# A change to a kernel

A Trainium2 kernel in raw Bass. Each change is traced through the code before it is run; then its result is given, and at the end why.

## The inputs

From the reference program:

~~~python
kernel_name = 'mk_decoder_preln_d2_seqx_r8_8fcdd1'
~~~

The reference program's inputs, by name, type and shape:

~~~text
x: float32 [2, 256, 512]
ctx_4096: float32 [2, 512, 512]
L0_xattn_x1_scale: float32 [1]
L0_xattn_x1_zp: float32 [1]
L0_xattn_x2_scale: float32 [1]
L0_xattn_x2_zp: float32 [1]
L0_ffn_w_gate: float32 [1376, 512]
L0_ffn_w_up: float32 [1376, 512]
L0_ffn_w_down: float32 [512, 1376]
L1_attn_freqs_cos: float32 [1, 64]
L1_attn_freqs_sin: float32 [1, 64]
L1_attn_wq: float32 [4096, 512]
L1_attn_wk: float32 [1024, 512]
L1_attn_wv: float32 [1024, 512]
L1_attn_wo: float32 [512, 4096]
L1_attn_k_cache: float32 [128, 32, 8, 128]
L1_attn_v_cache: float32 [128, 32, 8, 128]
L1_attn_block_idx: int32 [16]
L1_xattn_Wq: float32 [1536, 512]
L1_xattn_Wk: float32 [384, 512]
L1_xattn_Wv: float32 [384, 512]
L1_xattn_Wo: float32 [512, 1536]
L1_ffn_gate_w: float32 [512, 8]
L1_ffn_expert_w: float32 [8, 512, 512]
~~~

## The kernel

This version passes the check below. Parts that the changes do not touch are left out, as marked.

~~~python
from contextlib import ExitStack
import numpy as np
import concourse.bass as bass
from concourse import mybir
F32, BF16, U32, I32 = mybir.dt.float32, mybir.dt.bfloat16, mybir.dt.uint32, mybir.dt.int32
F8, FR = mybir.dt.float8e4, mybir.dt.float32r
ALU, ACT, AX = mybir.AluOpType, mybir.ActivationFunctionType, mybir.AxisListType
P = 128
B, S, D = 2, 256, 512
TOK = B * S
RT = TOK // P
KT = D // P
CTX = 512
TOPK = int(np.log(D))
LAGS = TOPK - 1
HALF = D // 2 + 1
MX = 32
INTER = 1376
IT = -(-INTER // P)
IP = IT * P
ROUND = 1.5 * 2.0 ** 23
EXPONENT = 0x7F800000
TINY = 2.0 ** -100
HD1, NH1, KV1 = 128, 32, 8
BLK, NSEL = 32, 16
HD2, NH2, KV2 = 96, 16, 4
GH = 4
KEYS = 768
KK = KEYS // P
NEXP = 8
UNITS = GH * RT
Q_UNITS = {5: (0, 0, KT), 8: (1, 0, KT), 11: (2, 0, KT), 14: (3, 0, KT // 2), 15: (3, KT // 2, KT)}
V_UNITS = {6: (0, 0, 3), 7: (0, 3, 6), 9: (1, 0, 3), 10: (1, 3, 6), 12: (2, 0, 3), 13: (2, 3, 6)}
NEW_V_UNITS = {0: 2, 1: 3}
Q_OUT = {6: 0, 9: 1, 12: 2}
V_OUT = {8: 0, 11: 1, 14: 2}
def decoder_kernel(nc, x, ctx, ctx_t, qscale, wgu, wd, dft, idft, nyq, freqs, wq1, wk1, wv1, wo1,
                   kcache, vcache, block_idx, wq2, wk2, wv2, wo2, gate_w, expert_w, out):
    es = ExitStack()
    with es:
        def sb(name, shape, dt=F32):
            return es.enter_context(nc.sbuf_tensor(name, shape, dt))
        def sem(name):
            return es.enter_context(nc.semaphore(name))
        X = sb("X", [P, RT, D])
        h_base = nc.sbuf_base
        H = sb("H", [P, RT, D])
        ht_base = nc.sbuf_base
        HT = sb("HT", [P, KT, TOK])
# ... lines 50 to 94 left out
        ARENA = 140480
        base = nc.sbuf_base
        arena = sb("arena", [P, ARENA // 4])
        def parts_at(name, address, n, rows=P):
            return nc.alloc_sbuf_tensor_at(name, [rows, n], FR, offset=address)[:, :].bitcast(F32)
        def at(offset, n, dt=F32):
            size = 2 if dt == BF16 else 1 if dt == F8 else 4
            v = arena[:, offset // 4:offset // 4 + -(-n * size // 4)]
            return v if dt == F32 else v.bitcast(dt)
        def at2(offset, n):
            return arena2[:, offset // 4:offset // 4 + n]
        EKSIZE, EVSIZE = KV2 * B * KEYS, B * KK * KV2 * HD2
        EK0 = at2(0, EKSIZE)[0:HD2].rearrange("p (h b t) -> p h b t", h=KV2, b=B)
        EV0 = at2(EKSIZE * 4, EVSIZE).rearrange("p (b k c) -> p b k c", b=B, k=KK)
        EK = at(0, EKSIZE)[0:HD2].rearrange("p (h b t) -> p h b t", h=KV2, b=B)
        EV = at(EKSIZE * 4, EVSIZE).rearrange("p (b k c) -> p b k c", b=B, k=KK)
        EKH = parts_at("EKH", base2, EKSIZE, HD2).rearrange("p (h b t) -> p h b t", h=KV2, b=B)
        KCH = parts_at("KCH", base2, 4096).rearrange("p (b g t) -> p b g t", b=NSEL, g=KV1)
        KNH = parts_at("KNH", base2 + 16384, 2048).rearrange("p (g t) -> p g t", g=KV1)
        WQH = parts_at("WQH", base2 + 24576, 2048).rearrange("p (j k c) -> p j k c", j=GH, k=KT)
        WOH = parts_at("WOH", base2 + 32768, 2048).rearrange("p (j o) -> p j o", j=GH)
        QTMP = at2(40960, 512)
        dft_sb = at(0, 2048).rearrange("p (k m f) -> p k m f", k=KT, m=KT)
        idft_sb = at(8192, 2 * HALF).rearrange("p (i l) -> p i l", i=2)
        nyq_sb = at(10304, HALF)
        SQ = at(11520, 2048).rearrange("p (m t) -> p m t", m=KT)
        CR = at(19712, 1024).rearrange("p (i l) -> p i l", i=2)
        G = at(23808, LAGS * D).rearrange("p (i f) -> p i f", i=LAGS)
        KC = at(0, 4096).rearrange("p (b g t) -> p b g t", b=NSEL, g=KV1)
        VC = at(16384, 4096).rearrange("p (t c) -> p t c", t=NSEL * BLK // P)
        KN = at(32768, 2048).rearrange("p (g t) -> p g t", g=KV1)
        VN = at(40960, 2048).rearrange("p (t c) -> p t c", t=S // P)
        EXW = at(0, 4096).rearrange("p (s k o) -> p s k o", s=2, k=KT)
        EXWL = parts_at("EXWL", base, 4096).rearrange("p (s k o) -> p s k o", s=2, k=KT)
        EXWH = parts_at("EXWH", base + 16384, 4096).rearrange("p (s k o) -> p s k o", s=2, k=KT)
        PR = at(49152, 4 * KEYS).rearrange("p (i k) -> p i k", i=4)
        PT = at(61440, 2 * KK * TOK).rearrange("p (i k t) -> p i k t", i=2, k=KK)
        WK1 = at(49152, 4096).rearrange("p (k c) -> p k c", k=KT)
        WV1 = [half.rearrange("p (k c) -> p k c", k=KT // 2) for half in (at(73728, 2048), at2(32768, 2048))]
        WK2 = at(49152, KT * KV2 * HD2).rearrange("p (k c) -> p k c", k=KT)
        WV2 = at(73728, KT * KV2 * HD2).rearrange("p (k c) -> p k c", k=KT)
        WN2 = HT[:].rearrange("p k t -> p (k t)")[:, 0:IP]
        blk2 = EV0[:, 0, CTX // P:KK, :].rearrange("p k c -> p (k c)")\
            [:, 0:4 * (IP // MX)].rearrange("p (i b) -> p i b", i=4)
        blkinvs = (blkinv[:], blk2[:, 0], blk2[:, 1])
        blkscales = (blkscale[:], blk2[:, 2], blk2[:, 3])
        WX = at(49152, 2 * IP).rearrange("p (i n) -> p i n", i=2)
        WN = at(60416, IP)
        WM = at(66048, IP)
        WQ8 = at(71680, 2 * IP, BF16).rearrange("p (i n) -> p i n", i=2)
        CTXT = at(77312, 2048).rearrange("p (k t) -> p k t", k=KT)
        CQ = at(86016, 4096, BF16).rearrange("p (b k f) -> p b k f", b=B, k=KT)
        EWK = at(94208, KT * KV2 * HD2).rearrange("p (k c) -> p k c", k=KT)
        EWV = at(100352, KT * KV2 * HD2).rearrange("p (k c) -> p k c", k=KT)
        CN = at(34048, 1024).rearrange("p (k f) -> p k f", k=2)
        HQT = at(34048, 2048, BF16).rearrange("p (k t) -> p k t", k=KT)
        CSD = at(38144, 1024).rearrange("p (b f) -> p b f", b=B)
        SG = at(38144, IP)
        I8 = at(43776, IP, F8)
        IQ = at(45184, IP, BF16)
        HQ = at(94208, 2048, BF16).rearrange("p (r f) -> p r f", r=RT)
        IQT = at(98304, IP, BF16).rearrange("p (k t) -> p k t", k=IT)
        H8 = at(101120, D, F8)
        WGU = at(106688, KT * 2 * IP, BF16).rearrange("p (k c) -> p k c", k=KT)
        WD = at(106688 + KT * 2 * IP * 2, IT * D, BF16).rearrange("p (k o) -> p k o", k=IT)
        WQ = at(86016, 2048).rearrange("p (j k c) -> p j k c", j=GH, k=KT)
        WO = at(94208, 2048).rearrange("p (j o) -> p j o", j=GH)
        QTH = parts_at("QTH", base + 102400, 2048).rearrange("p (j t) -> p j t", j=GH)
        OTH = parts_at("OTH", base + 110592, 2048).rearrange("p (j t) -> p j t", j=GH)
        VS = at(118784, B * KK * HD2)
        HTH = parts_at("HTH", base + 123392, 2048).rearrange("p (k t) -> p k t", k=KT)
        QT = at(131584, 2048).rearrange("p (j t) -> p j t", j=GH)
        KCL = parts_at("KCL", base, 4096).rearrange("p (b g t) -> p b g t", b=NSEL, g=KV1)
        KNL = parts_at("KNL", base + 32768, 2048).rearrange("p (g t) -> p g t", g=KV1)
        EKL = parts_at("EKL", base, EKSIZE, HD2).rearrange("p (h b t) -> p h b t", h=KV2, b=B)
        WQL = parts_at("WQL", base + 86016, 2048).rearrange("p (j k c) -> p j k c", j=GH, k=KT)
        WOL = parts_at("WOL", base + 94208, 2048).rearrange("p (j o) -> p j o", j=GH)
        QTL = parts_at("QTL", base + 131584, 2048).rearrange("p (j t) -> p j t", j=GH)
        HTL = parts_at("HTL", h_base, 2048).rearrange("p (k t) -> p k t", k=KT)
        OTL = parts_at("OTL", ht_base, 2048).rearrange("p (j t) -> p j t", j=GH)
        VS1 = VS[:, 0:KK * HD1].rearrange("p (k c) -> p k c", k=KK)
        VS2 = VS.rearrange("p (b k c) -> p b k c", b=B, k=KK)
        PS = es.enter_context(nc.psum_tensor("PS", [P, 8, 512], F32))
        def bank(n):
            return PS[:, n, :]
        def bankb(n):
            return PS[:, n, :].bitcast(BF16)
        SC = [PS[:, 0:2, :].rearrange("p a n -> p (a n)"), PS[:, 2:4, :].rearrange("p a n -> p (a n)")]
        B_PT, B_OT, B_MISC = (4, 5), 6, 7
        V_BANKS = (6, 7, 6, 7)
        LAST_BANKS = (7, 0, 1, 2)
        names = """x_in qs_in dft_in freqs_in gw_in bidx_in ctxn_in ctxt_in ew_in wx_in0 wx_in1 kc_in vc_in
            scales_ready wn_ready wq_rounded
            ek_in ev_in spilled kch_ready kcl_ready w_hi w_ready ht_hi ht_lo q_raw q_hi ot_hi exw_hi exw_ready
            wkv_in wo_in exw_in0 exw_in1 h2_out out_done
            consts ident rowbase_done iota_done pool_chain dve_chain
            ln_stats ln_centred ln_squared_d ln_squared_p ln_var ln_rstd h_ready ht_psum ht_act ht_dve
            dft_psum sq_ready power_ready corr_psum tap_diff tap_exp off_ready tap_added
            qs_ready cn_used cq_ready csum_psum csum_used q1_ready at_psum at_ready b_psum b_used
            wx_used wq8_ready wt_psum wt_ev ectx_psum ectx_ev
            hq_ready hqt_psum hqt_ready gu_psum tanh_ready up_used sg_free iq_ready iqt_psum iqt_ready
            down_psum down_used
            q_psum q_cos q_ready vn_psum vn_ev vs_ready
            sc_ready nmax_ready exp_done rsum_ready pn_ready pt_psum pt_ev_a pt_ev_d ot_psum ot_ev
            y_psum y_added
            lg_psum lg_diff lg_exp me_psum me_added""".split()
        s = {n: sem(n) for n in names}
        wq_in = [sem(f"wq_in{j}") for j in range(GH)]
        tap_in = [sem(f"tap_in{j}") for j in range(LAGS)]
        h2 = nc.dram_tensor("h2", (TOK, 2 * D), F32, kind="Internal").ap()
        ek_dram = nc.dram_tensor("ek_dram", (HD2, KV2 * B, CTX), F32, kind="Internal").ap()
        ev_dram = nc.dram_tensor("ev_dram", (P, B, CTX // P * KV2 * HD2), F32, kind="Internal").ap()
        h2_flat = h2.rearrange("a (b o) -> (a b) o", o=1)
        NCH = IT
        CHUNKS = [2 * D] * NCH + [IP] * (D // P)
        SHARED = 4
        CONTEXT_AT = {0: (0, 1), 1: (2, 3), 2: (4, 5), 3: (6, 7), 5: (8, 9), 6: (10, 11), 7: (12, 13), 8: (14, 15)}
        KPAIRS = KV1 // 2
        def q_weights(G, j):
            if isinstance(G, int) and G in (0, KV1):
                return 2 * GH * G + j + 1
            return 2 * GH * G - GH + j + 1
        def o_weights(g, last):
            return 2 * GH * g + (2 if last else 3) * GH
        WQ_SPLIT = {0: 0, 3: 1, 6: 2, 9: 3}
        WO_SPLIT = {10: 0, 11: 1, 12: 2, 13: 3}
        def fr(ap):
            return ap.bitcast(FR)
        def blocks(ap, n):
            return ap.rearrange("p (b e) -> p b e", e=MX)
        def spread(ap, nb):
            return ap[:, 0:nb].unsqueeze(2).broadcast_to([P, nb, MX])
        block = es.enter_context(nc.Block())
        @block.sync
        def _(sp):
            sp.dma_start(X[:], x.rearrange("(r p) f -> p r f", p=P)).then_inc(s["x_in"], 16)
            sp.dma_start(qs[:], qscale.partition_broadcast(P)).then_inc(s["qs_in"], 16)
            sp.dma_start(dft_sb, dft).then_inc(s["dft_in"], 16)
            def load_chunk(c):
                if c >= 2 + SHARED:
                    sp.wait_ge(s["wn_ready"], c - 1 - SHARED)
                elif c >= 2:
                    sp.wait_ge(s["wx_used"], c - 1)
                dst = WX[:, c % 2, 0:CHUNKS[c]]
                if c < NCH:
                    src = wgu[c * 2 * P:(c + 1) * 2 * P, :].rearrange("(t p) f -> p t f", p=P)
                    dst = dst.rearrange("p (t f) -> p t f", t=2)
                else:
                    src = wd[(c - NCH) * P:(c - NCH + 1) * P, :]
                sp.dma_start(dst, src).then_inc(s[f"wx_in{c % 2}"], 16)
            load_chunk(0)
            load_chunk(1)
            sp.dma_start(CN, ctx[0, 0:2 * P, :].rearrange("(k p) f -> p k f", p=P)).then_inc(s["ctxn_in"], 16)
            sp.dma_start(CTXT, ctx_t[0].rearrange("(k p) t -> p k t", p=P)).then_inc(s["ctxt_in"], 16)
            sp.dma_start(EWK, wk2).then_inc(s["ew_in"], 16)
            sp.dma_start(EWV, wv2).then_inc(s["ew_in"], 16)
            sp.dma_start(idft_sb, idft).then_inc(s["dft_in"], 16)
            sp.dma_start(nyq_sb[0:1, :], nyq).then_inc(s["dft_in"], 16)
            sp.dma_start(cs[:], freqs).then_inc(s["freqs_in"], 16)
            sp.dma_start(gw[:], gate_w).then_inc(s["gw_in"], 16)
            sp.dma_start(bidx[:], block_idx).then_inc(s["bidx_in"], 16)
            sp.wait_ge(s["h_ready"], RT)
            for c in range(2):
                sp.dma_start(h2[:, c * D:(c + 1) * D].rearrange("(r p) f -> p r f", p=P), H[:])\
                  .then_inc(s["h2_out"], 16)
            for n in range(1, 4):
                load_chunk(n + 1)
                sp.wait_ge(s["cn_used"], n)
                sp.dma_start(CN, ctx[n // 2, (n % 2) * 2 * P:(n % 2 + 1) * 2 * P, :]
                             .rearrange("(k p) f -> p k f", p=P)).then_inc(s["ctxn_in"], 16)
            load_chunk(5)
            sp.wait_ge(s["ectx_psum"], 8)
            sp.dma_start(CTXT, ctx_t[1].rearrange("(k p) t -> p k t", p=P)).then_inc(s["ctxt_in"], 16)
            for c in range(6, len(CHUNKS)):
                load_chunk(c)
            sp.wait_ge(s["ectx_ev"], 16)
            sp.dma_start(ek_dram, EK0[:, :, :, 0:CTX].rearrange("p h b t -> p (h b) t")).then_inc(s["spilled"], 16)
            sp.dma_start(ev_dram, EV0[:, :, 0:CTX // P, :].rearrange("p b k c -> p b (k c)")).then_inc(s["spilled"], 16)
            sp.wait_ge(s["bidx_in"], 16)
            sp.wait_ge(s["tap_added"], RT * (LAGS + 1))
            for q in range(P // BLK):
                with sp.Fori(0, NSEL * BLK // P) as t:
                    blk = sp.value_load(bidx[0:1, bass.ds(t * (P // BLK) + q, 1)], min_val=0, max_val=127)
                    sp.dma_start(KC[:, bass.ds(t * (P // BLK) + q, 1), :, :].rearrange("p a g t -> p (a g t)"),
                                 kcache[bass.ds(blk, 1)].rearrange("a p c -> p (a c)")).then_inc(s["kc_in"], 16)
                    sp.dma_start(VC[BLK * q:BLK * (q + 1), bass.ds(t, 1), :].rearrange("p a c -> p (a c)"),
                                 vcache[bass.ds(blk, 1)].rearrange("a p c -> p (a c)")).then_inc(s["vc_in"], 16)
            sp.wait_ge(s["wt_psum"], NCH + 2 * (D // P))
            sp.wait_ge(s["ectx_psum"], 16)
            sp.dma_start(WK1, wk1).then_inc(s["wkv_in"], 16)
            sp.wait_ge(s["spilled"], 32)
            for i in range(2):
                sp.dma_start(WV1[i], wv1[:, i * (KT // 2):(i + 1) * (KT // 2), :]).then_inc(s["wkv_in"], 16)
            def load_wq(w, j, group):
                sp.dma_start(WQ[:, j, :, 0:w.shape[4]],
                             w[bass.ds(group, 1), j]
                             .rearrange("a p k c -> p (a k) c")).then_inc(wq_in[j], 16)
            def load_wo(w, group):
                sp.dma_start(WO[0:w.shape[1]],
                             w[bass.ds(group, 1)].rearrange("a p j o -> p (a j) o")).then_inc(s["wo_in"], 16)
            def attention_loads(wq, wo, groups, g0):
                load_wo(wo, 0)
                for j in range(GH):
                    sp.wait_ge(s["q_psum"], KPAIRS + GH * g0 + j + 1)
                    load_wq(wq, j, 1)
                with sp.Fori(0, groups - 2) as g:
                    for j in range(GH):
                        sp.wait_ge(s["q_psum"], KPAIRS + GH * g0 + GH * (g + 1) + j + 1)
                        load_wq(wq, j, g + 2)
                    sp.wait_ge(s["y_psum"], RT * g0 + RT * (g + 1))
                    load_wo(wo, g + 1)
                sp.wait_ge(s["y_psum"], RT * (g0 + groups - 1))
                load_wo(wo, groups - 1)
            sp.wait_ge(s["b_psum"], RT)
            for j in range(GH):
                load_wq(wq1, j, 0)
            sp.wait_ge(s["down_used"], RT)
            attention_loads(wq1, wo1, KV1, 0)
# ... lines 313 to 337 left out
        def _(pool):
# ... lines 339 to 350 left out
            def layer_norm(stage):
                if stage < 3:
                    for r in range(2, RT):
                        pool.wait_ge(s["ln_centred"], RT * stage + 2 * r - 3)
                        pool.tensor_tensor(H[:, r, :], H[:, r, :], H[:, r, :], ALU.mult).then_inc(s["ln_squared_p"], 1)
                pool.wait_ge(s["ln_var"], stage + 1)
                pool.tensor_tensor(rstd[:], var_eps[:], minus_half[:], ALU.pow).then_inc(s["ln_rstd"], 1)
# ... lines 358 to 370 left out
            def gather(r, k):
                if r:
                    pool.wait_ge(s["tap_added"], (LAGS + 1) * (r - 1) + k + 2)
                pool.indirect_dma_start(G[:, k, :], None, h2_flat,
                                        bass.IndirectOffsetOnAxis(ap=tapoff[:, r, k:k + 1], axis=0))\
                    .then_inc(tap_in[k], 16)
            def normalised(c):
                n, nb = CHUNKS[c], CHUNKS[c] // MX
                pool.wait_ge(s["scales_ready"], c - SHARED + 1)
                pool.tensor_tensor(blocks((WN, WN2)[c % 2][:, 0:n], n), blocks(WX[:, c % 2, 0:n], n),
                                   spread(blkinvs[c % 3], nb), ALU.mult).then_inc(s["wn_ready"], 1)
            def scaled(c):
                n, nb = CHUNKS[c], CHUNKS[c] // MX
                q = WQ8[:, c % 2, 0:n]
                pool.wait_ge(s["wq_rounded"], c - SHARED + 1)
                pool.tensor_tensor(blocks(q, n), blocks(q, n), spread(blkscales[c % 3], nb), ALU.mult)\
                    .then_inc(s["wq8_ready"], 1)
            for k in range(LAGS):
                gather(0, k)
            normalised(SHARED)
            for c in range(SHARED, len(CHUNKS)):
                if c + 1 < len(CHUNKS):
                    normalised(c + 1)
# ... lines 394 to 397 left out
            def weight_lo(n, lo, raw, hi):
                pool.wait_ge(s["w_hi"], n)
                pool.tensor_tensor(fr(lo), raw, hi, ALU.subtract).then_inc(s["w_ready"], 1)
# ... lines 401 to 434 left out
            def values1(g, half):
                o, v = ((VS1[:, 0:4, :], VC), (VS1[:, 4:6, :], VN))[half]
                pool.tensor_copy(o, v[:, :, bass.ds(g * HD1, HD1)]).then_inc(s["vs_ready"], 1)
            def values2(g, b):
                pool.tensor_copy(VS2[:, b], EV[:, b, :, bass.ds(g * HD2, HD2)]).then_inc(s["vs_ready"], 1)
# ... lines 440 to 449 left out
        def _(act):
            def transposed(i):
                for k in (0, 2):
                    act.wait_ge(s["ht_psum"], KT * i + k + 1)
                    act.activation(HT[:, k, :], bank(k), ACT.Copy).then_inc(s["ht_act"], 1)
                if i:
                    for k in range(KT):
                        act.wait_ge(s["ht_act"], 2 * i + k // 2 + 1)
                        if k % 2:
                            act.wait_ge(s["ht_dve"], 2 * i + k // 2 + 1)
                        act.activation(fr(HTH[:, k, :]), HT[:, k, :], ACT.Copy).then_inc(s["ht_hi"], 1)
            def weight_hi(raw, hi):
                act.activation(fr(hi), raw, ACT.Copy).then_inc(s["w_hi"], 1)
            def context_step(n):
                act.wait_ge(s["ectx_psum"], n + 1)
                b, m = divmod(n, 8)
                if m < 4:
                    o, i = EK0[:, m, b, 0:CTX], bank(6 + n % 2)[0:HD2, :]
                else:
                    o, i = EV0[:, b, m - 4, :], bank(6 + n % 2)[:, 0:KV2 * HD2]
                act.activation(o, i, ACT.Copy).then_inc(s["ectx_ev"], 1)
            def weight_step(w):
                act.wait_ge(s["wt_psum"], w + 1)
                if w < NCH:
                    act.activation(WGU[:, :, w * 2 * P:(w + 1) * 2 * P],
                                   bankb(4 + w % 2).rearrange("p (k c) -> p k c", k=KT), ACT.Copy)\
                       .then_inc(s["wt_ev"], 1)
                else:
                    d, part = divmod(w - NCH, 2)
                    k0, k1 = (0, 8) if part == 0 else (8, IT)
                    act.activation(WD[:, k0:k1, d * P:(d + 1) * P],
                                   bankb(4 + w % 2)[:, 0:(k1 - k0) * P].rearrange("p (k c) -> p k c", c=P),
                                   ACT.Copy).then_inc(s["wt_ev"], 1)
# ... lines 483 to 493 left out
            def quantised_out(r, bk, psum, ready):
                act.wait_ge(s[psum], r + 1)
                act.activation(HQT[:, :, r * P:(r + 1) * P], bankb(bk)[:, 0:D].rearrange("p (k c) -> p k c", k=KT),
                               ACT.Copy).then_inc(s[ready], 1)
# ... lines 498 to 500 left out
            def gate_tanh(r):
                act.wait_ge(s["gu_psum"], r + 1)
                if r:
                    act.wait_ge(s["sg_free"], r)
                act.activation(SG, PS[:, 0:3, :].rearrange("p a n -> p (a n)")[:, 0:IP], ACT.Tanh, scale=0.5)\
                   .then_inc(s["tanh_ready"], 1)
            def inner_transposed(r):
                for part, (k0, k1) in enumerate(((0, 8), (8, IT))):
                    act.wait_ge(s["iqt_psum"], 2 * r + part + 1)
                    act.activation(IQT[:, k0:k1, :],
                                   bankb(6)[:, 0:(k1 - k0) * P].rearrange("p (k c) -> p k c", c=P),
                                   ACT.Copy).then_inc(s["iqt_ready"], 1)
# ... lines 513 to 525 left out
            def rope_cos(n, table):
                act.wait_ge(s["q_psum"], n + 1)
                act.wait_ge(s["q_ready"], n)
                act.activation(QTMP, bank(B_MISC), ACT.Copy, scale=table[:, 0:1]).then_inc(s["q_cos"], 1)
            def attention(first, groups, rotated, hd, new_values_out):
                def queries_out(G, j):
                    n = KPAIRS + GH * G + j
                    if rotated:
                        rope_cos(n, rope_q)
                    else:
                        act.wait_ge(s["q_psum"], n + 1)
                        act.activation(QT[0:hd, j, :], bank(B_MISC)[0:hd, :], ACT.Copy,
                                       scale=float(hd) ** -0.5).then_inc(s["q_raw"], 1)
                def head_out(G, j):
                    act.wait_ge(s["ot_psum"], GH * G + j + 1)
                    act.activation(fr(OTH[0:hd, j, :]), bank(B_OT)[0:hd, :], ACT.Copy).then_inc(s["ot_hi"], 1)
                def exps(U, slot, pair):
                    act.wait_ge(s["nmax_ready"], U + 1)
                    act.activation(PR[:, slot, :], SC[pair][:, 0:KEYS], ACT.Exp, bias=nmax[:, slot:slot + 1],
                                   accum_out=psum_exp[:, slot:slot + 1]).then_inc(s["exp_done"], 1)
                def group(g, tail, last):
                    for u in range(UNITS):
                        U = UNITS * g + u
# ... lines 549 to 588 left out
            def new_values_out1(n):
                act.wait_ge(s["vn_psum"], n + 1)
                act.activation(VN[:, n // 2, (n % 2) * 512:(n % 2 + 1) * 512], bank(V_BANKS[n]), ACT.Copy)\
                   .then_inc(s["vn_ev"], 1)
# ... lines 593 to 609 left out
            def new_values_out2(r):
                act.wait_ge(s["vn_psum"], 8 + r + 1)
                act.activation(EV[:, r // 2, 4 + r % 2, :], bank(V_BANKS[r])[:, 0:KV2 * HD2], ACT.Copy)\
                   .then_inc(s["vn_ev"], 1)
# ... lines 614 to 620 left out
            def expert_hi(i, e):
                act.wait_ge(s[f"exw_in{e}"], 16 * (i + 1))
                act.activation(fr(EXWH[:, e]), EXW[:, e], ACT.Copy).then_inc(s["exw_hi"], 1)
# ... lines 624 to 627 left out
        def _(dve):
            chain = [0]
            def step(ins):
                chain[0] += 1
                ins.then_inc(s["dve_chain"], 1)
                dve.wait_ge(s["dve_chain"], chain[0])
            def layer_norm(stage):
                if stage < 3:
                    def summed(out):
                        step(dve.tensor_reduce(parts2[:], parts[:].rearrange("p r (b e) -> p r b e", e=8),
                                               AX.X, ALU.add))
                        step(dve.tensor_reduce(out, parts2[:], AX.X, ALU.add))
# ... lines 640 to 672 left out
            def transposed(i):
                for k in (1, 3):
                    dve.wait_ge(s["ht_psum"], KT * i + k + 1)
                    dve.tensor_copy(HT[:, k, :], bank(k)).then_inc(s["ht_dve"], 1)
                if i:
                    for k in range(KT):
                        dve.wait_ge(s["ht_hi"], KT * (i - 1) + k + 1)
                        dve.tensor_tensor(fr(HTL[:, k, :]), HT[:, k, :], HTH[:, k, :], ALU.subtract)\
                           .then_inc(s["ht_lo"], 1)
            def block_scale(src, n, up, down, blkinv=blkinv, blkscale=blkscale, last=None):
                nb = n // MX
                step(dve.tensor_reduce(blkamax[:, 0:nb], blocks(src, n), AX.X, ALU.max, apply_absolute_value=True))
                a = blkamax[:, 0:nb].bitcast(U32)
                step(dve.tensor_scalar(a, a, EXPONENT, None, ALU.bitwise_and))
                step(dve.tensor_scalar(blkscale[:, 0:nb], blkamax[:, 0:nb], TINY, down, ALU.max, ALU.mult))
                if last:
                    dve.reciprocal(blkinv[:, 0:nb], blkscale[:, 0:nb]).then_inc(last, 1)
                    return
                step(dve.reciprocal(blkinv[:, 0:nb], blkscale[:, 0:nb]))
                if up != 1.0:
                    step(dve.tensor_scalar(blkinv[:, 0:nb], blkinv[:, 0:nb], up, None, ALU.mult))
            def weight_chunk(c):
                n = CHUNKS[c]
                nb = n // MX
                w, nn, mm, q = WX[:, c % 2, 0:n], WN[:, 0:n], WM[:, 0:n], WQ8[:, c % 2, 0:n]
                dve.wait_ge(s[f"wx_in{c % 2}"], 16 * (c // 2 + 1))
                block_scale(w, n, 1.0, 0.25)
                chain[0] += 1
                dve.tensor_tensor(blocks(nn, n), blocks(w, n), spread(blkinv, nb), ALU.mult)\
                   .then_inc(s["dve_chain"], 1)
                dve.wait_ge(s["dve_chain"], chain[0])
                step(dve.tensor_scalar(mm.bitcast(U32), nn.bitcast(U32), EXPONENT, None, ALU.bitwise_and))
                dve.sem_inc(s["wx_used"], 1)
                step(dve.tensor_scalar(mm, mm, 1.0, ROUND / 2, ALU.max, ALU.mult))
                step(dve.tensor_tensor(nn, nn, mm, ALU.add))
                if c >= 2:
                    dve.wait_ge(s["wt_psum"], c - 1 if c - 2 < NCH else NCH + 2 * (c - 2 - NCH) + 2)
                step(dve.tensor_tensor(q, nn, mm, ALU.subtract))
                step(dve.tensor_scalar(q, q, 6.0, -6.0, ALU.min, ALU.max))
                dve.tensor_tensor(blocks(q, n), blocks(q, n), spread(blkscale, nb), ALU.mult)\
                   .then_inc(s["wq8_ready"], 1)
            def chunk_scales(c):
                dve.wait_ge(s[f"wx_in{c % 2}"], 16 * (c // 2 + 1))
                if c >= SHARED + 3:
                    dve.wait_ge(s["wq8_ready"], c - 2)
                block_scale(WX[:, c % 2, 0:CHUNKS[c]], CHUNKS[c], 1.0, 0.25, blkinvs[c % 3], blkscales[c % 3],
                            s["scales_ready"])
            def chunk_rounded(c):
                n = CHUNKS[c]
                nn, mm, q = (WN, WN2)[c % 2][:, 0:n], WM[:, 0:n], WQ8[:, c % 2, 0:n]
                dve.wait_ge(s["wn_ready"], c - SHARED + 1)
                step(dve.tensor_scalar(mm.bitcast(U32), nn.bitcast(U32), EXPONENT, None, ALU.bitwise_and))
                step(dve.tensor_scalar(mm, mm, 1.0, ROUND / 2, ALU.max, ALU.mult))
                step(dve.tensor_tensor(nn, nn, mm, ALU.add))
                dve.wait_ge(s["wt_psum"], c - 1 if c - 2 < NCH else NCH + 2 * (c - 2 - NCH) + 2)
                step(dve.tensor_tensor(q, nn, mm, ALU.subtract))
                dve.tensor_scalar(q, q, 6.0, -6.0, ALU.min, ALU.max).then_inc(s["wq_rounded"], 1)
            def act_quant(dst, src, n, q8):
                nb = n // MX
                block_scale(src, n, 1.0, 16.0)
                step(dve.tensor_tensor(blocks(src, n), blocks(src, n), spread(blkinv, nb), ALU.mult))
                step(dve.tensor_scalar(q8, src, 7.5 / 64, -7.5 / 64, ALU.min, ALU.max, saturate=False))
                return dve.tensor_tensor(blocks(dst, n), blocks(q8, n), spread(blkscale, nb), ALU.mult)
            dve.wait_ge(s["x_in"], 16)
            layer_norm(0)
            dve.wait_ge(s["qs_in"], 16)
            dve.reciprocal(inv_s[:], qs[:].rearrange("p (i c) -> p c i", c=2)[:, 0, :]).then_inc(s["qs_ready"], 1)
            step(dve.tensor_tensor(s12[:], qs[:, 0:1], qs[:, 2:3], ALU.mult))
            step(dve.tensor_scalar(dz[:], qs[:].rearrange("p (i c) -> p c i", c=2)[:, 1, :], -1.0, 128.0,
                                   ALU.mult, ALU.add))
            step(dve.tensor_scalar(dzs[:], dz[:], s12[:, 0:1], None, ALU.mult))
            step(dve.tensor_scalar(dconst[:], dzs[:, 0:1], dz[:, 1:2], float(D), ALU.mult, ALU.mult))
            transposed(0)
            dve.wait_ge(s["freqs_in"], 16)
            dve.tensor_copy(rope_k[:, 0:1], cs[:, 0:1])
            dve.tensor_copy(rope_k[0:64, 1:2], cs[0:64, 1:2])
            step(dve.tensor_scalar(rope_k[64:128, 1:2], cs[64:128, 1:2], -1.0, None, ALU.mult))
            step(dve.tensor_scalar(rope_q[:], rope_k[:], float(HD1) ** -0.5, None, ALU.mult))
            dve.wait_ge(s["iota_done"], 1)
            step(dve.tensor_copy(iota8[:], iota8i[:]))
            weight_chunk(0)
            weight_chunk(1)
            dve.wait_ge(s["sq_ready"], KT)
            for i in range(2):
                dve.tensor_tensor(SQ[:, i, :], SQ[:, i, :], SQ[:, i + 2, :], ALU.add).then_inc(s["power_ready"], 1)
            weight_chunk(2)
            for r in range(RT):
                dve.wait_ge(s["corr_psum"], r + 1)
                c = CR[:, r % 2, :]
                dve.tensor_copy(c[:, 1:HALF], bank(r)[:, 1:HALF])
                dve.tensor_copy(c[:, HALF:D], bank(r)[:, HALF - 2:0:-1])
                dve.tensor_copy(tapv[:, r, LAGS:TOPK], bank(r)[:, 0:1])
                step(dve.memset(c[:, 0:1], -3.0e38))
                step(dve.max(top8[:, r, :], c))
                step(dve.max_index(top_at[:, r, :], top8[:, r, :], c))
                step(dve.tensor_copy(tapv[:, r, 0:LAGS], top8[:, r, 0:LAGS]))
            dve.wait_ge(s["rowbase_done"], 1)
            step(dve.tensor_scalar(rowbase[:], rowbase[:], 2.0 * D, None, ALU.mult))
            dve.tensor_tensor(tapoff[:], top_at[:, :, 0:LAGS],
                              rowbase[:].unsqueeze(2).broadcast_to([P, RT, LAGS]), ALU.add)\
               .then_inc(s["off_ready"], 1)
            step(dve.tensor_reduce(tapm[:], tapv[:], AX.X, ALU.max))
            dve.tensor_tensor(tapv[:], tapv[:], tapm[:].unsqueeze(2).broadcast_to([P, RT, TOPK]), ALU.subtract)\
               .then_inc(s["tap_diff"], 1)
            weight_chunk(3)
            dve.wait_ge(s["tap_exp"], 1)
            step(dve.tensor_reduce(tapm[:], tapw[:], AX.X, ALU.add))
            step(dve.reciprocal(tapm[:], tapm[:]))
            step(dve.tensor_tensor(tapw[:], tapw[:], tapm[:].unsqueeze(2).broadcast_to([P, RT, TOPK]), ALU.mult))
            chunk_scales(SHARED)
            for c in range(SHARED, len(CHUNKS)):
                if c + 1 < len(CHUNKS):
                    chunk_scales(c + 1)
                chunk_rounded(c)
            n = 0
            for r in range(RT):
                for k in range(-1, LAGS):
                    if k >= 0:
                        dve.wait_ge(tap_in[k], 16 * (r + 1))
                    src = H[:, r, :] if k < 0 else G[:, k, :]
                    w = tapw[:, r, TOPK - 1:TOPK] if k < 0 else tapw[:, r, k:k + 1]
                    dve.scalar_tensor_tensor(X[:, r, :], src, w, X[:, r, :], ALU.mult, ALU.add)\
                       .then_inc(s["tap_added"], 1)
                    n += 1
                    dve.wait_ge(s["tap_added"], n)
            layer_norm(1)
            for b in range(B):
                dve.wait_ge(s["csum_psum"], b + 1)
                dve.tensor_scalar(CSD[:, b, :], bank(4 + b), dzs[:, 0:1], None, ALU.mult).then_inc(s["csum_used"], 1)
            dve.wait_ge(s["h_ready"], 2 * RT)
            for r in range(RT):
                h = H[:, r, :]
                step(dve.tensor_scalar(h, h, inv_s[:, 0:1], qs[:, 1:2], ALU.mult, ALU.add))
                step(dve.tensor_scalar(h, h, 0.0, 255.0, ALU.max, ALU.min))
                dve.tensor_scalar(HQ[:, r, :], h, ROUND, -(ROUND + 128.0), ALU.add, ALU.add)\
                   .then_inc(s["q1_ready"], 1)
            for r in range(RT):
                dve.wait_ge(s["q1_ready"], r + 1)
                ins = dve.tensor_reduce(rowsum[:, r:r + 1], HQ[:, r, :], AX.X, ALU.add)
            step(ins)
            step(dve.tensor_scalar(rowsum[:], rowsum[:], dzs[:, 1:2], dconst[:, 0:1], ALU.mult, ALU.add))
            for r in range(RT):
                dve.wait_ge(s["b_psum"], r + 1)
                step(dve.scalar_tensor_tensor(H[:, r, :], bank(4 + r), s12[:, 0:1], CSD[:, r // 2, :],
                                              ALU.mult, ALU.add))
                dve.scalar_tensor_tensor(X[:, r, :], H[:, r, :], rowsum[:, r:r + 1], X[:, r, :],
                                         ALU.add, ALU.add).then_inc(s["b_used"], 1)
            dve.wait_ge(s["b_used"], RT)
            layer_norm(2)
            dve.wait_ge(s["h_ready"], 3 * RT)
            for r in range(RT):
                act_quant(HQ[:, r, :], H[:, r, :], D, H8).then_inc(s["hq_ready"], 1)
                dve.wait_ge(s["hq_ready"], r + 1)
            def down_added(r):
                dve.wait_ge(s["down_psum"], r + 1)
                dve.tensor_tensor(X[:, r, :], X[:, r, :], bank(7), ALU.add).then_inc(s["down_used"], 1)
                dve.wait_ge(s["down_used"], r + 1)
                dve.bn_stats(stats[:, r, :], X[:, r, :]).then_inc(s["ln_stats"], 1)
            for r in range(RT):
                dve.wait_ge(s["tanh_ready"], r + 1)
                step(dve.scalar_tensor_tensor(SG, SG, 1.0, PS[:, 0:3, :].rearrange("p a n -> p (a n)")[:, 0:IP],
                                              ALU.add, ALU.mult))
                dve.scalar_tensor_tensor(SG, SG, 0.5, PS[:, 3:6, :].rearrange("p a n -> p (a n)")[:, 0:IP],
                                         ALU.mult, ALU.mult).then_inc(s["up_used"], 1)
                dve.wait_ge(s["up_used"], r + 1)
                if r:
                    dve.wait_ge(s["iqt_psum"], 2 * r)
                act_quant(IQ, SG, IP, I8).then_inc(s["iq_ready"], 1)
                dve.sem_inc(s["sg_free"], 1)
                if r:
                    down_added(r - 1)
            down_added(RT - 1)
            dve.wait_ge(s["down_used"], RT)
            def rotate(n, bk, dst, table):
                dve.wait_ge(s["q_cos"], n + 1)
                dve.scalar_tensor_tensor(dst[0:64, :], bank(bk)[64:128, :], table[64:128, 1:2], QTMP[0:64, :],
                                         ALU.mult, ALU.add)
                dve.scalar_tensor_tensor(dst[64:128, :], bank(bk)[0:64, :], table[0:64, 1:2], QTMP[64:128, :],
                                         ALU.mult, ALU.add).then_inc(s["q_raw"], 1)
            def split_rows(n, lo, raw, hi):
                dve.wait_ge(s["q_raw"], n + 1)
                dve.tensor_copy(fr(hi), raw).then_inc(s["q_hi"], 1)
                dve.wait_ge(s["q_hi"], n + 1)
                dve.tensor_tensor(fr(lo), raw, hi, ALU.subtract).then_inc(s["q_ready"], 1)
            def attention(first, groups, rotated, hd, last_queries):
                def row_max(U, slot, pair):
                    dve.wait_ge(s["sc_ready"], U + 1)
                    dve.tensor_reduce(nmax[:, slot:slot + 1], SC[pair][:, 0:KEYS], AX.X, ALU.max, negate=True)\
                       .then_inc(s["nmax_ready"], 1)
                def row_sum(U, slot):
                    dve.wait_ge(s["exp_done"], U + 1)
                    dve.reciprocal(rsum[:, slot:slot + 1], psum_exp[:, slot:slot + 1]).then_inc(s["rsum_ready"], 1)
                def queries_out(G, j):
                    if rotated:
                        n = KPAIRS + GH * G + j
                        rotate(n, B_MISC, QT[:, j, :], rope_q)
                def queries_split(G, j):
                    split_rows(KPAIRS + GH * G + j, QTL[0:hd, j, :], QT[0:hd, j, :], QTH[0:hd, j, :])
                def head_out(G, j):
                    dve.wait_ge(s["ot_hi"], GH * G + j + 1)
                    dve.tensor_tensor(fr(OTL[0:hd, j, :]), bank(B_OT)[0:hd, :], OTH[0:hd, j, :], ALU.subtract)\
                       .then_inc(s["ot_ev"], 1)
                def output_added(G, r, bk):
                    dve.wait_ge(s["y_psum"], RT * G + r + 1)
                    dve.tensor_tensor(X[:, r, :], X[:, r, :], bank(bk), ALU.add).then_inc(s["y_added"], 1)
                    if r == RT - 1:
                        dve.wait_ge(s["y_added"], RT * (G + 1))
                def group(g, tail, last):
                    for u in range(UNITS):
                        U = UNITS * g + u
                        dve.wait_ge(s["pt_psum"], 2 * U + 1)
                        dve.tensor_copy(PT[:, (u // 4) % 2, 0:3, u % 4 * P:(u % 4 + 1) * P],
# ... lines 885 to 918 left out
            def first_rows(n):
                if n < KPAIRS:
                    dst, hi, lo = (k[:, 2 * n:2 * n + 2, :].rearrange("p g t -> p (g t)") for k in (KN, KNH, KNL))
                else:
                    dst, hi, lo = (q[:, n - KPAIRS, :] for q in (QT, QTH, QTL))
                if n == 0:
                    dve.wait_ge(s["spilled"], 32)
                rotate(n, 4 + n % 4, dst, rope_k if n < KPAIRS else rope_q)
                split_rows(n, lo, dst, hi)
# ... lines 928 to 941 left out
            def first_queries(j):
                split_rows(KPAIRS + NH1 + j, QTL[0:HD2, j, :], QT[0:HD2, j, :], QTH[0:HD2, j, :])
# ... lines 944 to 948 left out
            def expert_lo(n, e):
                dve.wait_ge(s["exw_hi"], n + 1)
                dve.tensor_tensor(fr(EXWL[:, e]), EXW[:, e], EXWH[:, e], ALU.subtract).then_inc(s["exw_ready"], 1)
# ... lines 952 to 974 left out
            def two_experts(i, last):
                for e in range(2):
                    for r in range(RT):
                        dve.wait_ge(s["me_psum"], RT * (2 * i + e) + r + 1)
                        dve.scalar_tensor_tensor(X[:, r, :], bank(4 * e + r), wexp[:, r, bass.ds(2 * i + e, 1)],
                                                 X[:, r, :], ALU.mult, ALU.add).then_inc(s["me_added"], 1)
                    dve.wait_ge(s["me_added"], RT * (2 * i + e + 1))
                    if not last:
                        expert_lo(2 * i + e + 2, e)
# ... lines 984 to 988 left out
        def _(pe):
            def transposed(i):
                for r in range(RT):
                    pe.wait_ge(s["h_ready"], RT * (i and i + 2) + r + 1)
                    for k in range(KT):
                        mm = pe.transpose(bank(k)[:, r * P:(r + 1) * P], H[:, r, k * P:(k + 1) * P], identf[:])
                        if r == RT - 1:
                            mm.then_inc(s["ht_psum"], 1)
            def ht_ready(i):
                pe.wait_ge(s["ht_act"], 2 * (i + 1))
                pe.wait_ge(s["ht_dve"], 2 * (i + 1))
# ... lines 1000 to 1057 left out
            def quantised_transposed(r, bk):
                for k in range(KT):
                    mm = pe.transpose(bankb(bk)[:, k * P:(k + 1) * P], HQ[:, r, k * P:(k + 1) * P], identb[:])
                return mm
# ... lines 1062 to 1071 left out
            def ffn_input(r):
                pe.wait_ge(s["hq_ready"], r + 1)
                if r >= 2:
                    pe.wait_ge(s["hqt_ready"], r - 1)
                quantised_transposed(r, 6 + r % 2).then_inc(s["hqt_psum"], 1)
            ffn_input(0)
            WIDTHS = [(0, 512), (512, 1024), (1024, IP)]
            def gate_up(r):
                pe.wait_ge(s["hqt_ready"], r + 1)
                if r:
                    pe.wait_ge(s["tanh_ready"], r)
                    pe.wait_ge(s["up_used"], r)
                for half in range(2):
                    for w, (c0, c1) in enumerate(WIDTHS):
                        for k in range(KT):
                            mm = pe.matmul(bank(3 * half + w)[:, 0:c1 - c0], HQT[:, k, r * P:(r + 1) * P],
                                           WGU[:, k, half * IP + c0:half * IP + c1], start=k == 0, stop=k == KT - 1)
                mm.then_inc(s["gu_psum"], 1)
# ... lines 1090 to 1113 left out
            def product(out, xh, xl, yh, yl, start, stop):
                pe.matmul(out, fr(xh), fr(yh), start=start, stop=False)
                pe.matmul(out, fr(xh), fr(yl), start=False, stop=False)
                return pe.matmul(out, fr(xl), fr(yh), start=False, stop=stop)
            def project_q(j, G, bk, hd, k0=0, k1=KT):
                pe.wait_ge(s["w_ready"], q_weights(G, j))
                for k in range(k0, k1):
                    mm = product(bank(bk)[0:hd, :], WQH[:, j, k, 0:hd], WQL[:, j, k, 0:hd], HTH[:, k, :], HTL[:, k, :],
                                 k == 0, k == KT - 1)
                if k1 == KT:
                    mm.then_inc(s["q_psum"], 1)
            def attention(first, groups, hd, keys, new_values):
                def scores(g, U, u, pair):
                    j, r = divmod(u, RT)
                    rows = slice(r * P, (r + 1) * P)
                    for part, (c0, c1) in enumerate(((0, 512), (512, KEYS))):
                        mm = product(SC[pair][:, c0:c1], QTH[0:hd, j, rows], QTL[0:hd, j, rows],
                                     *keys(g, r // 2, part), True, True)
                    mm.then_inc(s["sc_ready"], 1)
# ... lines 1133 to 1150 left out
                def project_out(g, r, bk, last=False):
                    if r == 0:
                        pe.wait_ge(s["w_ready"], o_weights(g, last))
                        pe.wait_ge(s["ot_ev"], GH * (g + 1))
                    rows = slice(r * P, (r + 1) * P)
                    for j in range(GH):
                        mm = product(bank(bk), OTH[0:hd, j, rows], OTL[0:hd, j, rows], WOH[0:hd, j, :], WOL[0:hd, j, :],
                                     j == 0, j == GH - 1)
                    mm.then_inc(s["y_psum"], 1)
                def group(g, tail, last):
                    for u in range(UNITS):
                        U = UNITS * g + u
# ... lines 1163 to 1231 left out
            def new_values1(n, bk):
                for k in range(KT):
                    mm = pe.matmul(bank(bk), HT[:, k, (n // 2) * P:(n // 2 + 1) * P],
                                   WV1[k // 2][:, k % 2, (n % 2) * 512:(n % 2 + 1) * 512], start=k == 0, stop=k == KT - 1)
                mm.then_inc(s["vn_psum"], 1)
            def new_values2(r, bk):
                for k in range(KT):
                    mm = pe.matmul(bank(bk)[:, 0:KV2 * HD2], HT[:, k, r * P:(r + 1) * P], WV2[:, k, :],
                                   start=k == 0, stop=k == KT - 1)
                mm.then_inc(s["vn_psum"], 1)
            pe.wait_ge(s["q_ready"], KPAIRS + 1)
            pe.wait_ge(s["kcl_ready"], 4)
            def keys1(g, b, part):
                gs = bass.ds(g, 1)
                if part == 0:
                    return [k[:, :, gs, :].rearrange("p b a t -> p b (a t)") for k in (KCH, KCL)]
                return [k[:, gs, :].rearrange("p a t -> p (a t)") for k in (KNH, KNL)]
            def keys2(g, b, part):
                c0, c1 = ((0, 512), (512, KEYS))[part]
                return [k[:, bass.ds(g - KV1, 1), b, c0:c1].rearrange("p a t -> p (a t)") for k in (EKH, EKL)]
# ... lines 1252 to 1277 left out
            def two_experts(i, banks_used):
                for e in range(2):
                    pe.wait_ge(s["exw_ready"], 2 * i + e + 1)
                    for r in range(RT):
                        if banks_used:
                            pe.wait_ge(s["me_added"], RT * (2 * i - 2 + e) + r + 1)
                        for k in range(KT):
                            rows = slice(r * P, (r + 1) * P)
                            mm = product(bank(4 * e + r), HTH[:, k, rows], HTL[:, k, rows], EXWH[:, e, k, :],
                                         EXWL[:, e, k, :], k == 0, k == KT - 1)
                        mm.then_inc(s["me_psum"], 1)
# ... lines 1289 to 1304 left out
def kernel(**inputs):
# ... lines 1306 to 1310 left out
    def tiled(w):
        return w.reshape(-1, P, w.shape[1]).transpose(1, 0, 2)
    def halves(w):
        return _np.concatenate([w[..., 0::2], w[..., 1::2]], -1)
    def per_head(w, hd):
        w = w.reshape(-1, GH, hd, KT, P).transpose(0, 1, 4, 3, 2)
        return w
    def padded(w, rows, cols):
        z = _np.zeros((rows, cols), w.dtype)
        z[:w.shape[0], :w.shape[1]] = w
        return z
    fwd, inv, nyq = tables()
    ctx = a["ctx_4096"]
    data = {
# ... lines 1325 to 1331 left out
        "freqs": _np.stack([_np.tile(a["L1_attn_freqs_cos"][0], 2), _np.tile(a["L1_attn_freqs_sin"][0], 2)], 1),
# ... lines 1333 to 1348 left out
    for name, v in data.items():
        v = _np.ascontiguousarray(v)
        arrays[f"in_{name}"] = v
        args.append(nc.dram_tensor(f"in_{name}", v.shape, _mybir.dt.from_np(v.dtype), kind="ExternalInput").ap())
    args.append(nc.dram_tensor("out_0", (TOK, D), _mybir.dt.float32, kind="ExternalOutput").ap())
# ... lines 1354 to 1357 left out
~~~

## The check

Each version is built for the chip and then run in the instruction-level simulator with its race detector on. The run must end, and the outputs must be finite and agree with the reference within bounds. A version can fail by a data race, a semaphore race, a deadlock, NaN or inf, wrong values, a read of memory that it has not written, or a refusal by the build. The simulator fills memory that was never written with NaN and refuses most reads of bytes that still belong to an earlier tile.

## Change 1, to the kernel above

~~~diff
--- before.py
+++ after.py
@@ -207,7 +207,7 @@
         h2_flat = h2.rearrange("a (b o) -> (a b) o", o=1)
         NCH = IT
         CHUNKS = [2 * D] * NCH + [IP] * (D // P)
-        SHARED = 4
+        SHARED = 5
         CONTEXT_AT = {0: (0, 1), 1: (2, 3), 2: (4, 5), 3: (6, 7), 5: (8, 9), 6: (10, 11), 7: (12, 13), 8: (14, 15)}
         KPAIRS = KV1 // 2
         def q_weights(G, j):
~~~

### Trace

1. The diff has one hunk: `SHARED` goes from 4 to 5. It is read in `load_chunk` (choice between `wx_used` and `wn_ready`, and the wait value), in Pool's `normalised`, `scaled` and its loop start, and in DVE's `chunk_scales`, `chunk_rounded` and the loop start. Buffers touched include the WX slots, WN/WN2, WQ8 and the `blkinvs`/`blkscales` sets. Semaphores include `wx_used`, `wn_ready`, `scales_ready`, `wq_rounded`, `wq8_ready`, `wx_in0/1`.

2. Chunk list. INTER = 1376 gives IT = 11, so `CHUNKS` has 11 + 4 = 15 entries, 0 to 14. Which path handles each? On DVE the calls are literal: `weight_chunk(0)`, `weight_chunk(1)`, `weight_chunk(2)`, `weight_chunk(3)`. Then come `chunk_scales(SHARED)` and `for c in range(SHARED, len(CHUNKS))`. With 5 these start at chunk 5. The stretch of DVE code between the first call and the loop is printed whole and holds no `weight_chunk(4)`. Chunk 4 therefore has no owner.

3. SP loads, by hand. `load_chunk(0)` and `(1)` wait on nothing. For c = 2, 3, 4, 5 the branch is `elif c >= 2`, with `wx_used` >= 1, 2, 3, 4, exactly the old waits. For c = 6 the old code took `c >= 2 + SHARED` (6 >= 6) and waited for `wn_ready` >= 1. Now 6 >= 7 is false, so the wait is `wx_used` >= 5. For c = 7 it would be `wn_ready` >= 1, and for c = 14 `wn_ready` >= 8.

4. Who raises `wx_used`? `dve.sem_inc(s["wx_used"], 1)` stands in `weight_chunk` only, once per call. Four calls give a final value of 4. Could `chunk_scales` or `chunk_rounded` raise it? They raise `scales_ready` and `wq_rounded`. Pool's `normalised` raises `wn_ready`. Could a left-out line raise it? The left-out DVE ranges sit inside layer_norm or after the attention helpers. Those after the helpers lie behind the stuck loop in DVE's program order. The layer_norm lines cannot be read, but the passing version needed only four units of `wx_used` (waits up to 4 at c = 5), one for each `weight_chunk`. No printed line supplies a fifth.

5. DVE side, tested independently of `wx_used`. `chunk_scales(5)` waits `wx_in1` >= 16 * (5 // 2 + 1) = 48, met by chunks 1, 3, 5. It writes set 5 % 3 = 2 and raises `scales_ready` to 1. The loop at c = 5 first calls `chunk_scales(6)`, which waits `wx_in0` >= 64. Chunks 0, 2 and 4 give 48, and the fourth unit of 16 is chunk 6, which SP holds at `wx_used` >= 5. DVE is in order, so nothing later on it runs. This closes a ring: SP waits for DVE's fifth count, and DVE waits for SP's chunk 6.

6. Pool side. `normalised(5)` waits `scales_ready` >= 1 and raises `wn_ready` to 1. Next, in the loop at c = 5, `normalised(6)` waits `scales_ready` >= 2, which only the blocked `chunk_scales(6)` would give. Pool stops as well.

7. Could wrong data or a race come first? `normalised(5)` writes WN2, which lies over HT, earlier relative to other chunk work than before. Is HT still being read by the transform matmuls? DVE reaches `chunk_scales(5)` only after all four `corr_psum` waits and the `tap_exp` wait. The correlation results come after the transform of HT, so the write is behind those reads as far as printed; the matmul lines themselves are left out. It reads WX slot 1, loaded with chunk 5. SP's next load, chunk 6, targets slot 0 and never issues, so no overwrite meets it.

8. Could PE consume slot contents of WQ8 under a shifted count? `wq8_ready` reaches 4 from the four `weight_chunk` calls. `scaled(5)` would need `wq_rounded` >= 1, from `chunk_rounded(5)`, which stands behind `chunk_scales(6)` on DVE. The count stays at 4, so the stale slot 0 is not released as chunk 4 through this semaphore. PE's weight transposes are left out and are not guessed at. The set 2 scales at `blk2[:, 1]` and `blk2[:, 3]` were chunk 5's set before as well, and context writes to EV0 reach only k = m - 4, 0 to 3, clear of the k = 4, 5 columns.

9. Weighing. The missing chunk 4 would yield wrong WGU columns, but the run never gets to use them. The unmet `wx_used` >= 5 on SP, with DVE at `wx_in0` >= 64, holds on every schedule and depends on no timing. The nearest rival is the HT overlay in step 7, which looks ordered by the `corr_psum` chain. The forecast is that SP, DVE and Pool stop for ever and the simulator reports a deadlock.

Verdict before the run: it deadlocks (chance of passing: 2 in 100).

### Result

The version deadlocked.

~~~text
DeadlockException: Deadlock detected!
simulate(): machine quiescent with 36 timeline(s) still parked — deadlock:
  core 0 I-104: parked on SemWait { wait: SyncWait { sync_type: semaphore, id: 170, ant_name: Some("wx_used"), wait_mode: sem_ge_imm, wait_value: Some(5), wait_reg: None }, receive_overhead_ns: 0 }
  core 0 I-1196: parked on SemWait { wait: SyncWait { sync_type: semaphore, id: 172, ant_name: Some("wt_psum"), wait_mode: sem_ge_imm, wait_value: Some(5), wait_reg: None }, receive_overhead_ns: 8 }
  core 0 I-2501: parked on SemWait { wait: SyncWait { sync_type: semaphore, id: 109, ant_name: Some("wx_in0"), wait_mode: sem_ge_imm, wait_value: Some(64), wait_reg: None }, receive_overhead_ns: 7 }
[cut]
~~~

## Trying a fix

Steps 2 to 5 found this. I-104 is SP's `load_chunk(6)` at `wx_used` >= 5 after four raises; I-1196 wants `wt_psum` >= 5, likely ACT's `weight_step(4)` lacking chunk 4. The message is cut. Repair: `weight_chunk(4)` where DVE used to begin chunk 4, after `tap_exp`.

~~~diff
--- before.py
+++ after.py
@@ -780,4 +780,5 @@
             step(dve.reciprocal(tapm[:], tapm[:]))
             step(dve.tensor_tensor(tapw[:], tapw[:], tapm[:].unsqueeze(2).broadcast_to([P, RT, TOPK]), ALU.mult))
+            weight_chunk(4)
             chunk_scales(SHARED)
             for c in range(SHARED, len(CHUNKS)):
~~~

The fifth `weight_chunk` raises `wx_used` and `wq8_ready` to 5, freeing chunk 6 and giving chunk 4 its data. Its wait, `wt_psum` >= 3, is the one the old `chunk_rounded(4)` made. Chunk 4 uses scale set 0, rewritten only by the later `chunk_scales(6)`. Pool's write of WN2 over HT still follows the `corr_psum` waits. The left-out PE and Pool lines are the remaining risk, a small one if they follow `SHARED` and the counts. Chance of passing: 90 in 100.

The patched version passed the check.

The pass confirms that chunk 4 needed a DVE owner; `SHARED` stays 5, so the path shared with Pool still begins at chunk 5. The patch cures the fault, though it was not run on a chip. The literal 4 needs another call if `SHARED` rises again. The forecast's "rewritten only by the later `chunk_scales(6)`" is false: `chunk_scales(9)`, `chunk_scales(12)` and `act_quant` rewrite set 0 too. The engine of I-1196 stays an inference: the printed `weight_step(4)` waits for `wt_psum` >= 5, but its call is left out.

## Why change 1 failed

The deciding rule, that a wait above the total of all increments never ends, comes from the code, and the message confirms it. With `SHARED` = 4, the four literal `weight_chunk` calls matched the highest `wx_used` wait, 4 at chunk 5, and the path shared with Pool began at chunk 4, right after the last literal call. A chip would hang too: the Trainium skill's "Debugging Trainium Hangs" lists unsatisfiable semaphore waits among the causes.

The trace in hindsight. The forecast was right. Steps 2 to 5 decided it, and their counts hold. The word "ring" in step 5 is wrong: no printed raise of `wx_used` stands behind DVE's wait for chunk 6, so SP's wait lacks a fifth raise altogether, and DVE and Pool only stop behind SP. The doubt in step 4 about left-out DVE lines is settled, since SP stayed parked at the fifth count. Step 7 leaned on left-out matmul lines. The patched version does not settle its WN2-over-HT order for the failing version, because there `normalised(5)` runs after `weight_chunk(4)`; the early order was not run to a clean end. The second fault, chunk 4's missing WGU columns, is absent from the patched version, where `weight_chunk(4)` supplies the quantised data.

To carry over. When a constant moves the boundary between two ways of processing a series of chunks, check that literal calls below the boundary still cover every index, and recount each semaphore whose increments come from only one side against the waits derived from the constant.
